# A change to a kernel

A Trainium2 kernel in raw Bass. Each change is traced through the code before it is run; then its result is given, and at the end why.

## The inputs

From the reference program:

~~~python
kernel_name = 'mk_early_fusion_d1_tok_img1024_r4_171921'
~~~

The reference program's inputs, by name, type and shape:

~~~text
x: float32 [16, 3, 112, 112]
txt: float32 [16, 77, 256]
L0_tok_W: float32 [256, 768]
L0_tok_b: float32 [256]
L0_attn_W_attn: float32 [3072, 256]
L0_attn_b_attn: float32 [3072]
L0_attn_W_proj: float32 [256, 1024]
L0_attn_b_proj: float32 [256]
L0_ffn_in_proj_w: float32 [4, 768, 256]
L0_ffn_in_proj_b: float32 [4, 768]
L0_ffn_out_proj_w: float32 [4, 256, 256]
L0_ffn_out_proj_b: float32 [4, 256]
L0_ffn_ln1_w: float32 [4, 256]
L0_ffn_ln1_b: float32 [4, 256]
L0_ffn_lin1_w: float32 [4, 1024, 256]
L0_ffn_lin1_b: float32 [4, 1024]
L0_ffn_lin2_w: float32 [4, 256, 1024]
L0_ffn_lin2_b: float32 [4, 256]
L0_ffn_ln2_w: float32 [4, 256]
L0_ffn_ln2_b: float32 [4, 256]
L0_ffn_gate_w: float32 [4, 256]
L0_ffn_gate_b: float32 [4]
~~~

## The kernel

This version passes the check below. Parts that the changes do not touch are left out, as marked.

~~~python
from contextlib import ExitStack
import concourse.bass as bass
from concourse import mybir
F32 = mybir.dt.float32
F32R = mybir.dt.float32r
U32 = mybir.dt.uint32
ALU = mybir.AluOpType
ACT = mybir.ActivationFunctionType
AX_X = mybir.AxisListType.X
B = 16
T = 126
NI = 49
D = 256
KD = D // 128
NP = 6
H = 16
G = 4
J = H // G
HD = 64
KY = H * HD // 128
ED = D // H
E = 4
K = 2
SLOTS = B * K
DFF = 1024
KF = DFF // 128
BUDGET = 49
EXTRA = 56 - BUDGET
EPS = 1e-5
FULL = 3.0e38
TAKEN = -3.4e38
OFF = 1.0e38
C_ID = 0
C_E16 = C_ID + 128
C_HEAD = C_E16 + B * K
NC = C_HEAD + 2
# ... lines 37 to 42 left out
class Turn:
    def __init__(self, pair, c):
        self.pair, self.c, self.par = pair, c, c % 2
    def n(self, per=1, j=0):
        return self.pair * (2 * per) + (per * self.c + j)
    def halves(self, per, j):
        return self.pair * per + (per * (self.c // 2) + j)
    def back(self, k):
        return Turn(self.pair, self.c - k)
    def first(self):
        return isinstance(self.pair, int) and self.c == 0
def at_least(eng, sem, value):
    if isinstance(value, int) and value <= 0:
        return
    eng.wait_ge(sem, value)
def apart(eng):
    eng.nop(nofuse=True)
class Chain:
    def __init__(self, eng, sem, turn, per):
        self.eng, self.sem, self.turn, self.per, self.j = eng, sem, turn, per, 0
    def __call__(self, ins):
        self.j += 1
        assert self.j <= self.per
        ins.then_inc(self.sem, 1)
        self.eng.wait_ge(self.sem, self.turn.n(self.per, self.j))
        apart(self.eng)
    def end(self):
        assert self.j == self.per, self.j
# ... lines 71 to 77 left out
def pipeline(eng, step, n, depth=3):
    def stages(t):
        return [0 <= t - k < n for k in range(depth)]
    first = depth + 1 + (n - depth - 1) % 2
    for t in range(first):
        step(Turn(0, t), stages(t))
    with eng.Fori(0, (n - first) // 2) as pair:
        for k in range(2):
            step(Turn(pair, first + k), [True] * depth)
    for t in range(n, n + depth - 1):
        step(Turn(0, t), stages(t))
def early_fusion_layer(nc, patches, txt, consts, masks_in, w_tok, b_tok, w_qkv, b_qk, b_v, w_proj, b_proj,
                       w_qk, w_v, w_out, w_l1, w_l2, b_qk_e, b_l1, vec_a, vec_b, gate_w, gate_b, out):
    top = ExitStack()
    with top:
        def sem(name):
            return top.enter_context(nc.semaphore(name))
        def sb(name, shape, dt=F32, ctx=top):
# ... lines 96 to 102 stand in the diff
        va = sb("va", [T, E, NVA])
# ... lines 104 to 109 stand in the diff
        loaded_masks = sem("loaded_masks")
        loaded_tok = sem("loaded_tok")
        loaded_btok = sem("loaded_btok")
        loaded_wqkv = [sem(f"loaded_w{x}") for x in "qkv"]
        loaded_bqk = sem("loaded_bqk")
        loaded_bv = sem("loaded_bv")
# ... lines 116 to 121 stand in the diff
                return sb("attn_" + name, shape, dt, ph)
            masks = s1("masks", [T, NM])
            wtok = s1("wtok", [128, NP, D])
            wqkv = s1("wqkv", [128, KD, 3 * H * HD])
# ... lines 126 to 144 left out
            mv2 = s1("mv2", [T, 2])
            ve2 = s1("ve2", [T, 1])
# ... lines 147 to 159 left out
            att = s1("att", [T, G, J, T])
            nm = s1("nm", [T, G, J])
# ... lines 162 to 167 stand in the diff
            wval_high, wval_low = sem("wval_high"), sem("wval_low")
# ... lines 169 to 173 left out
            set_up, bqs_set, ch_h2 = sem("set_up"), sem("bqs_set"), sem("ch_h2")
# ... lines 175 to 178 left out
            PT_copied, yT_copied = sem("PT_copied"), sem("yT_copied")
# ... lines 180 to 188 stand in the diff
                    def load(a, first=False):
                        if not first:
                            sp.wait_ge(tok_done, a.n(1, -1))
                        sp.dma_start(patch[a.par][:, :, :], patches[a.n()]).then_inc(in_patch[a.par], 16)
                        if not first:
                            sp.wait_ge(hb_done, a.n(1, -1))
                            sp.wait_ge(z_done, a.n(1, -1))
                        sp.dma_start(h[a.par][NI:T, :], txt[a.n()]).then_inc(in_txt[a.par], 16)
                    def load_w(part):
                        cols = slice(part * H * HD, (part + 1) * H * HD)
                        sp.dma_start(wqkv[:, :, cols], w_qkv[:, :, cols]).then_inc(loaded_wqkv[part], 16)
                    load(Turn(0, 0), True)
                    sp.dma_start(wtok[:, :, :], w_tok).then_inc(loaded_tok, 16)
# ... lines 202 to 205 left out
                    sp.dma_start(wproj[:, :, :], w_proj).then_inc(loaded_proj, 16)
# ... lines 207 to 210 left out
                def _(pe):
                    mm = nc.tensor.matmul
# ... lines 213 to 257 left out
                    def scores(c, half):
                        if half == 0:
                            pe.wait_ge(q_copied, c.n(2, 2))
                            pe.wait_ge(k_copied, c.n(2, 2))
                            at_least(pe, y_done, c.n(4, 0))
                            at_least(pe, yT_low, c.n(2, 0))
                        for j in range(J):
                            for q in range(2):
                                rows, chunk = slice(64 * q, 64 * q + 64), half * 4 + j
                                last = mm(heads_ps[half * 2 + q][0:T, j * T:(j + 1) * T], qT[c.par][rows, chunk, :],
                                          kT[c.par][rows, chunk, :], start=True, stop=True)
                                if j == J - 1:
# ... lines 270 to 275 left out
                    def weigh_v(c, g):
                        pe.wait_ge(PT_copied, c.n(4, g + 1))
                        if g == 0:
                            pe.wait_ge(v_copied, c.n(2, 2))
                        for j in range(J):
                            head = g // 2 * 8 + 2 * j + g % 2
# ... lines 282 to 287 stand in the diff
                            c8 = f * 4 + j
                            last = nc.tensor.transpose(heads_ps[2 * f][:, j * T:(j + 1) * T],
                                                       y[:, 2 * c8:2 * c8 + 2, :].rearrange("p a d -> p (a d)"), idT)
                        last.then_inc(yT_done, 1)
                    def project(c, f):
                        pe.wait_ge(yT_low, c.n(2, f + 1))
                        for c8 in range(f * 4, f * 4 + 4):
                            last = three_passes(nc.tensor, x0[0:T, 0:D], (yT_h[:, c8, :], yT_l[:, c8, :]),
                                                (wproj_h[:, c8, :], wproj_l[:, c8, :]), c8 == 0, c8 == KY - 1)
# ... lines 297 to 303 stand in the diff
                            qk_fill(m, 0)
# ... lines 305 to 316 left out
                        if on[1]:
# ... lines 318 to 320 left out
                            mm(x1[0:T, 0:T], masks[:, M_UP:M_UP + T], relu0[:, :],
                               start=True, stop=True).then_inc(ff_done, 1)
                        if on[2]:
                            weigh_v(c, 0)
# ... lines 325 to 330 stand in the diff
                        if on[1]:
                            v_fill(m, 0)
                        if on[2]:
                            transpose_y(c, 0)
                            weigh_v(c, 2)
                            weigh_v(c, 3)
                        if on[1]:
                            v_fill(m, 1)
                        if on[2]:
# ... lines 340 to 348 left out
                        if on[0]:
# ... lines 350 to 363 stand in the diff
                        low_part(v, wtok_l[:, k:k + 2, :], wtok[:, k:k + 2, :], wtok_h[:, k:k + 2, :]).then_inc(wtok_low, 1)
                    dve.wait_ge(loaded_btok, 16)
                    def biased_scores(c, g):
# ... lines 367 to 371 left out
                        v.tensor_tensor(att[:, g, :, :], heads_ps[g][0:T, 0:J * T].rearrange("p (j k) -> p j k", j=J),
                                        bm[c.par][:, :].unsqueeze(1).to_broadcast([T, J, T]), ALU.add).then_inc(ch_c, 1)
# ... lines 374 to 388 left out
                    def outputs_of_heads(c, g):
# ... lines 390 to 393 left out
                        v.reciprocal(rden[:, g, :].unsqueeze(2), got[:, :, HD:HD + 1]).then_inc(ch_c, 1)
                        dve.wait_ge(ch_c, c.n(8, 4 + g + 1))
                        yv = y[:, :, :].rearrange("p (f j q) d -> p f q j d", f=2, q=2)
                        v.tensor_tensor(yv[:, g // 2, g % 2, :, :], got[:, :, 0:HD],
                                        rden[:, g, :].unsqueeze(2).to_broadcast([T, J, HD]),
                                        ALU.mult).then_inc(y_done, 1)
                    def tokens_and_stats(a):
                        link = Chain(dve, ch_a, a, 1)
                        dve.wait_ge(tok_done, a.n(1, 1))
                        at_least(dve, hb_done, a.n(1, -1))
                        v.tensor_tensor(h[a.par][0:NI, :], x0[0:NI, 0:D], btok[:, :], ALU.add).then_inc(h_done, 1)
# ... lines 405 to 415 left out
                    def norm(a):
                        dve.wait_ge(stats_done, a.n(1, 1))
                        dve.wait_ge(rstd_done, a.n(1, 1))
                        at_least(dve, zT_done, a.n())
                        v.tensor_scalar(z[:, :], h[a.par][:, :], mv[:, 0:1], rstd[:, 0:1],
                                        ALU.subtract, ALU.mult).then_inc(z_done, 1)
                    def step(t, on):
                        a, m, c, d = t, t.back(1), t.back(2), t.back(3)
                        link = Chain(dve, ch_t, m, 16)
                        def take(rounds):
                            for r in rounds:
                                src = order if r == 0 else left
                                link(v.max(eight[:, :], src[:, :]))
                                link(v.match_replace(left[:, :], eight[:, :], src[:, :], TAKEN))
                        if on[2]:
                            biased_scores(c, 0)
                            biased_scores(c, 1)
# ... lines 433 to 439 stand in the diff
                            apart(dve)
                            v.bn_stats(st2[:, :], hc).then_inc(ch_h2, 1)
                            dve.wait_ge(ch_h2, d.n(2, 2))
                            apart(dve)
                            v.bn_aggr(mv2[:, :], st2[:, :]).then_inc(h2_done, 1)
# ... lines 445 to 451 left out
                        if on[1]:
# ... lines 453 to 456 left out
                            v.scalar_tensor_tensor(out=relu0[:, :], in0=x1[0:T, 0:T], scalar=0.0,
                                                   in1=masks[:, M_KEEP:M_KEEP + T], op0=ALU.max,
                                                   op1=ALU.mult).then_inc(relu_done, 1)
                            copy_k(m, 1)
                            dve.wait_ge(ff_done, m.n(1, 1))
                            link(v.scalar_tensor_tensor(out=order[:, 0:T], in0=x1[0:T, 0:T], scalar=-1.0,
                                                        in1=masks[:, M_ORDER:M_ORDER + T], op0=ALU.mult, op1=ALU.add))
# ... lines 464 to 466 left out
                        if on[1]:
                            take((0, 1))
# ... lines 469 to 475 stand in the diff
                            outputs_of_heads(c, 2)
                            outputs_of_heads(c, 3)
                        if on[1]:
                            if m.first():
                                dve.wait_ge(loaded_bv, 16)
                        if on[2]:
# ... lines 482 to 488 stand in the diff
                            copy_v(m, 1)
                            take((5, 6))
                            link(v.scalar_tensor_tensor(out=kept[:, :], in0=left[:, 0:T], scalar=TAKEN,
                                                        in1=idT, op0=ALU.is_equal, op1=ALU.max))
                            v.scalar_tensor_tensor(out=pen[:, :], in0=kept[:, :], scalar=OFF,
                                                   in1=masks[:, M_PEN:M_PEN + T], op0=ALU.mult,
                                                   op1=ALU.add).then_inc(ch_h, 1)
                            dve.wait_ge(ch_h, m.n(1, 1))
                            v.scalar_tensor_tensor(out=bm[m.par][:, :], in0=x1[0:T, 0:T], scalar=-1.0,
                                                   in1=pen[:, :], op0=ALU.mult, op1=ALU.add).then_inc(bm_done, 1)
# ... lines 499 to 501 left out
                def _(act):
                    act.dma_start(cst[:, :], consts).then_inc(loaded_const, 16)
                    act.dma_start(btok[:, :], b_tok.partition_broadcast(NI)).then_inc(loaded_btok, 16)
                    act.dma_start(bproj[:, :], b_proj.partition_broadcast(T)).then_inc(loaded_bproj, 16)
# ... lines 506 to 511 left out
                    act.dma_start(bv[:, :], b_v.partition_broadcast(T)).then_inc(loaded_bv, 16)
                    act.wait_ge(loaded_bqk, 16)
                    a.mul(bqs[:, :], bqk[:, 0:8], HD ** -0.5).then_inc(bqs_set, 1)
# ... lines 515 to 528 left out
                    def copy_pt(c, g):
# ... lines 530 to 532 left out
                        a.copy(PT[:, g, :, :].rearrange("p j k -> p (j k)"), heads_ps[g][0:T, 0:J * T]).then_inc(PT_copied, 1)
                    def copy_yt(c, f):
                        act.wait_ge(yT_done, c.n(2, f + 1))
                        if f == 0:
                            at_least(act, proj_done, c.n())
# ... lines 538 to 548 stand in the diff
                            copy_q(m, 0)
# ... lines 550 to 560 left out
                        if on[2]:
                            copy_pt(c, 2)
# ... lines 563 to 568 stand in the diff
                            at_least(act, zT_low, a_.n())
                            a.copy(zT[:, :, :].rearrange("p c k -> p (c k)"), q0[:, 0:KD * T]).then_inc(zT_copied, 1)
                        if a_.first():
                            act.wait_ge(loaded_wqkv[2], 16)
# ... lines 573 to 580 stand in the diff
                    g.memset(half_exp[:, :], -0.5).then_inc(pool_consts, 1)
                    pool.wait_ge(pool_consts, 1)
                    def step(t, on):
                        a, c = t, t.back(2)
                        if on[0]:
# ... lines 586 to 595 left out
                            link = Chain(pool, ch_pa, a, 1)
# ... lines 597 to 601 left out
                            g.tensor_tensor(rstd[:, :], ve[:, :], half_exp[:, :], ALU.pow).then_inc(rstd_done, 1)
                            apart(pool)
                            g.tensor_tensor(h2[:, bass.ds(a.n(), 1), :].rearrange("p a d -> p (a d)"),
                                            h[a.par][:, :], bproj[:, :], ALU.add).then_inc(hb_done, 1)
# ... lines 606 to 609 left out
                            apart(pool)
                            low_part(g, zT_l[:, :, :], zT[:, :, :], zT_h[:, :, :]).then_inc(zT_low, 1)
                            if a.first():
                                pool.wait_ge(wval_high, 1)
                                low_part(g, wval_l[:, :, :], wqkv[:, :, 2 * H * HD:3 * H * HD], wval_h[:, :, :]).then_inc(wval_low, 1)
                            if t.back(1).first():
# ... lines 616 to 622 stand in the diff
                            mr = mr2[:, bass.ds(c.n(), 1), :].rearrange("p a d -> p (a d)")
# ... lines 624 to 630 stand in the diff
                return sb("moe_" + name, shape, dt, ph)
            wqk_s = [s2(f"wqk_s{i}", [128, KD, 2 * D]) for i in range(2)]
            wl1_s = [s2(f"wl1_s{i}", [128, KD, DFF]) for i in range(2)]
            wl2_h, wl2_l = (s2(f"wl2_{x}", [128, KF, E, D], F32R) for x in "hl")
# ... lines 635 to 645 stand in the diff
            idx8 = s2("idx8", [B, 8], U32)
            ex = s2("ex", [B, 8])
            den = s2("den", [B, 1])
# ... lines 649 to 654 stand in the diff
            eV = [s2(f"eV{i}", [T, H, ED + 1]) for i in range(2)]
# ... lines 656 to 658 left out
            enm = s2("enm", [T, G, J])
            eP = s2("eP", [T, G, J, T])
            ePT = s2("ePT", [T, 2, J, T])
            erd = s2("erd", [T, G, J])
            eo = s2("eo", [T, H, ED])
# ... lines 664 to 670 stand in the diff
            bqk_e = s2("bqk_e", [128, 4, E])
            bq_masked = s2("bq_masked", [128, 2, 2, E])
            bl1 = s2("bl1", [128, KF, E])
            hidden = s2("hidden", [128, 4, T])
            hT_h, hT_l = (s2(f"hT_{x}", [128, KF, T], F32R) for x in "hl")
            st1, st2b = s2("st1", [T, 6]), s2("st2b", [T, 6])
# ... lines 677 to 692 stand in the diff
            eS, eMax, eExp, eT, ePTc = sem("eS"), sem("eMax"), sem("eExp"), sem("eT"), sem("ePTc")
# ... lines 694 to 700 left out
            def expert(eng, s):
                return eng.value_load(chosen[0:1, bass.ds(s.n(), 1)], min_val=0, max_val=E - 1)
            def vec_of(table, e, col, n):
                return table[:, bass.ds(e, 1), col:col + n].rearrange("p e n -> p (e n)")
# ... lines 705 to 718 stand in the diff
                            e = expert(sp, a)
                            at_least(sp, qkT_mm, a.n(1, -1))
                            sp.dma_start(wqk_s[a.par][:, :, :], w_qk[bass.ds(e, 1)].rearrange("e p k n -> p (e k) n")
                                         ).then_inc(in_wqk[a.par], 16)
                        if on[2]:
                            e = expert(sp, c)
                            if isinstance(c.pair, int) and c.c < 2:
                                sp.wait_ge(wl2_low_pool, c.c + 1)
                            at_least(sp, l1_mm, c.n(2, -2))
                            sp.dma_start(wl1_s[c.par][:, :, :], w_l1[bass.ds(e, 1)].rearrange("e p k n -> p (e k) n")
                                         ).then_inc(in_wl1[c.par], 16)
                        if on[6] and o.par == 1:
# ... lines 731 to 764 stand in the diff
                        def scores(half):
                            for j in range(J):
                                for r in (2 * half, 2 * half + 1):
                                    rows = slice(32 * r, 32 * r + 32)
                                    last = mm(heads_ps[r][0:T, j * T:(j + 1) * T], eqT[b.par][rows, j % 2, j // 2, :],
# ... lines 770 to 806 left out
                        def linear2(ks):
                            for k in ks:
                                if k % 4 == 0:
                                    pe.wait_ge(hT_low, c.n(2, k // 4 + 1))
                                high, low = (w[:, k, bass.ds(ec, 1), :].rearrange("p e n -> p (e n)") for w in (wl2_h, wl2_l))
                                last = three_passes(nc.tensor, q0[0:T, 0:D], (hT_h[:, k, :], hT_l[:, k, :]), (high, low),
                                                    k == 0, k == KF - 1)
                            if ks[-1] == KF - 1:
                                last.then_inc(l2_mm, 1)
                        if on[0] and a.par == 0:
                            pe.wait_ge(z2_done, a.halves(1, 1))
# ... lines 818 to 873 left out
                        if on[1]:
# ... lines 875 to 880 left out
                            for k in range(KD):
                                last = nc.tensor.transpose(x0[:, k * T:(k + 1) * T],
# ... lines 883 to 889 stand in the diff
                                pe.wait_ge(hT_cp, c.n(2, 2))
                            elif on[0]:
                                pe.wait_ge(v_cp, a.n(1, 1))
                            for k in range(KD):
                                last = mm(q1[0:T, 0:D], oT[:, k, :],
                                          wout[:, k, bass.ds(eb, 1), :].rearrange("p e n -> p (e n)"),
# ... lines 896 to 902 stand in the diff
                    v = nc.vector
# ... lines 904 to 934 stand in the diff
                    v.reciprocal(rde[:, :], den[:, :]).then_inc(ge_v, 1)
                    dve.wait_ge(ge_v, 7)
                    v.tensor_scalar(gk[:, :], ex[:, 0:K], rde[:, 0:1], None, ALU.mult).then_inc(ge_v, 1)
# ... lines 938 to 947 stand in the diff
                        def greatest(r):
                            dve.wait_ge(eS, b.n(4, r + 1))
                            v.tensor_reduce(enm[:, r, :], heads_ps[r][0:T, 0:J * T].rearrange("p (j k) -> p j k", j=J),
# ... lines 951 to 955 left out
                        if on[3]:
# ... lines 957 to 959 left out
                            v.tensor_tensor(r2[:, :], q0[0:T, 0:D], xb[:, :], ALU.add).then_inc(ch2, 1)
                            dve.wait_ge(ch2, d.n(2, 1))
                            apart(dve)
                            v.bn_stats(st2b[:, :], r2[:, :]).then_inc(ch2, 1)
# ... lines 964 to 969 left out
                        if on[0]:
# ... lines 971 to 979 left out
                            v.tensor_tensor(ekT[a.par][:, :, :], x1[:, KD * T:2 * KD * T].rearrange("p (c k) -> p c k", c=KD),
                                            bqk_e[:, 2:4, bass.ds(e, 1)].to_broadcast([128, KD, T]), ALU.add).then_inc(qkT_cp, 1)
# ... lines 982 to 986 left out
                        def copy_pt(r):
                            dve.wait_ge(eT, b.n(4, r + 1))
                            at_least(dve, ePV, b.n(4, 0) if r < 2 else b.n(4, r - 1))
                            v.tensor_copy(ePT[:, r % 2, :, :].rearrange("p j k -> p (j k)"),
                                          heads_ps[r][0:T, 0:J * T]).then_inc(ePTc, 1)
                        def outputs_of_heads(r):
# ... lines 993 to 1000 left out
                            v.tensor_tensor(ov[:, :, r, :, :], got[:, :, :, 0:ED],
                                            erd[:, r, :].rearrange("p (c q) -> p c q", c=2).unsqueeze(3).to_broadcast([T, 2, 2, ED]),
                                            ALU.mult).then_inc(eY, 1)
# ... lines 1004 to 1027 left out
                        if on[0] and a.par == 1:
                            dve.wait_ge(z2T_done, a.halves(1, 1))
                            dve.wait_ge(zb_done, a.n(1, 1))
                            norm2(z2[:, :], a.halves(1, 1) % B).then_inc(z2_done, 1)
                        if on[1]:
# ... lines 1033 to 1035 left out
                            v.tensor_tensor(r1[:, :], q1[0:T, 0:D], zb[b.par][:, :], ALU.add).then_inc(ch1, 1)
                            dve.wait_ge(ch1, b.n(2, 1))
                            apart(dve)
                            v.bn_stats(st1[:, :], r1[:, :]).then_inc(ch1, 1)
# ... lines 1040 to 1043 left out
                            if b.first():
                                dve.wait_ge(ld_vb, 16)
                            dve.wait_ge(r1_done, b.n(1, 1))
                            dve.wait_ge(rs1_done, b.n(1, 1))
                            v.tensor_scalar(r1[:, :], r1[:, :], mv1[:, 0:1], rs1[:, 0:1],
                                            ALU.subtract, ALU.mult).then_inc(ch3, 1)
                            dve.wait_ge(ch3, b.n(2, 1))
                            v.tensor_tensor(r1[:, :], r1[:, :], vec_of(vb, eb, V_W1, D), ALU.mult).then_inc(ch3, 1)
# ... lines 1052 to 1054 left out
                            v.tensor_tensor(x1s[:, :], r1[:, :], vec_of(vb, eb, V_B1, D), ALU.add).then_inc(x1_done, 1)
                    pipeline(dve, step, SLOTS, 4)
                @block.scalar
                def _(act):
                    a_ = nc.scalar
                    for e in range(E):
                        act.dma_start(stage[e].rearrange("p (k n) -> p k n", k=KF), w_l2[:, :, e, :]).then_inc(in_stage[e], 16)
                    act.dma_start(vb[:, :, :], vec_b.partition_broadcast(T)).then_inc(ld_vb, 16)
# ... lines 1063 to 1079 stand in the diff
                            act.wait_ge(z2T_done, a.halves(1, 1))
                            at_least(act, v_mm, a.n())
                            a_.copy(z2T[:, :, :].rearrange("p c k -> p (c k)"), x0[:, 0:KD * T]).then_inc(z2T_copied, 1)
# ... lines 1083 to 1090 left out
                        def hidden_layer(f):
# ... lines 1092 to 1100 left out
                            a_.copy(hT_h[:, 4 * f:4 * f + 4, :], hidden[:, :, :]).then_inc(hT_cp, 1)
# ... lines 1102 to 1104 left out
                        if on[2]:
# ... lines 1106 to 1108 left out
                            a_.copy(x1T[:, :, :].rearrange("p c k -> p (c k)"), x0[:, 0:KD * T]).then_inc(x1T_cp, 1)
# ... lines 1110 to 1115 left out
                        if on[1]:
                            act.wait_ge(oT_done, b.n(1, 1))
                            at_least(act, out_mm, b.n())
                            a_.copy(oT[:, :, :].rearrange("p c k -> p (c k)"), x0[:, 0:KD * T]).then_inc(oT_cp, 1)
# ... lines 1120 to 1122 left out
                    pipeline(act, step, SLOTS)
                @block.gpsimd
                def _(pool):
                    g = nc.gpsimd
                    for e in range(2):
                        pool.wait_ge(wl2_high, e + 1)
# ... lines 1129 to 1135 stand in the diff
                        if on[0]:
                            e = expert(pool, a)
                            pool.wait_ge(z2_done, a.halves(1, 1))
                            at_least(pool, r1_done, a.n(1, -1))
                            apart(pool)
                            g.tensor_tensor(zb[a.par][:, :], z2[:, :], vec_of(va, e, V_OUT, D), ALU.add).then_inc(zb_done, 1)
                        if on[1]:
                            e = expert(pool, b)
                            link = Chain(pool, p1, b, 1)
# ... lines 1145 to 1149 left out
                            g.tensor_tensor(rs1[:, :], ve1[:, :], half_exp[:, :], ALU.pow).then_inc(rs1_done, 1)
# ... lines 1151 to 1154 left out
                        if on[2]:
                            e = expert(pool, c)
                            link = Chain(pool, p2, c, 6)
# ... lines 1158 to 1174 left out
                            g.tensor_tensor(hb, r2[:, :], hb, ALU.add).then_inc(acc_done, 1)
# ... lines 1176 to 1232 left out
~~~

## The check

Each version is built for the chip and then run in the instruction-level simulator with its race detector on. The run must end, and the outputs must be finite and agree with the reference within bounds. A version can fail by a data race, a semaphore race, a deadlock, NaN or inf, wrong values, a read of memory that it has not written, or a refusal by the build. The simulator fills memory that was never written with NaN and refuses most reads of bytes that still belong to an earlier tile.

## Change 1, to the kernel above

~~~diff
--- before.py
+++ after.py
@@ -96,7 +96,6 @@
             return ctx.enter_context(nc.sbuf_tensor(name, shape, dt))
         banks = [top.enter_context(nc.psum_tensor(f"bank{i}", [128, 512], F32)) for i in range(8)]
         heads_ps, q0, q1, x0, x1 = banks[0:4], banks[4], banks[5], banks[6], banks[7]
-        idx_dram = nc.dram_tensor("chosen_experts", [B, K], U32).ap()
         cst = sb("cst", [128, NC])
         wv = sb("wv", [128, KD, E, D])
         wout = sb("wout", [128, KD, E, D])
@@ -104,6 +103,10 @@
         h2 = sb("h2", [T, B, D])
         mr2 = sb("mr2", [T, B, 2])
         half_exp = sb("half_exp", [T, 1])
+        ones = sb("ones", [128, T])
+        mean = sb("mean", [128, KD, B])
+        gw = sb("gw", [128, KD, E])
+        gb = sb("gb", [B, E])
         ident = cst[:, C_ID:C_ID + 128]
         idT = cst[0:T, C_ID:C_ID + T]
         loaded_const = sem("loaded_const")
@@ -116,6 +119,7 @@
         loaded_bproj = sem("loaded_bproj")
         loaded_proj = sem("loaded_proj")
         loaded_experts = sem("loaded_experts")
+        loaded_gate = sem("loaded_gate")
         pool_consts = sem("pool_consts")
         with ExitStack() as ph:
             def s1(name, shape, dt=F32):
@@ -162,6 +166,7 @@
             PT = s1("PT", [T, G, J, T])
             rden = s1("rden", [T, G, J])
             y = s1("y", [T, H, HD])
+            z2 = s1("z2", [T, D])
             yT_h = s1("yT_h", [128, KY, T], F32R)
             yT_l = s1("yT_l", [128, KY, T], F32R)
             wtok_high, wtok_low = sem("wtok_high"), sem("wtok_low")
@@ -180,9 +185,10 @@
             h_done, stats_done, z_done = sem("h_done"), sem("stats_done"), sem("z_done")
             k_copied, v_copied, att_done, y_done = sem("k_copied"), sem("v_copied"), sem("att_done"), sem("y_done")
             relu_done, bm_done, h2_done = sem("relu_done"), sem("bm_done"), sem("h2_done")
-            rstd_done, hb_done, rstd2_done = sem("rstd_done"), sem("hb_done"), sem("rstd2_done")
+            rstd_done, hb_done = sem("rstd_done"), sem("hb_done")
             ch_a, ch_t, ch_c, ch_h = sem("ch_a"), sem("ch_t"), sem("ch_c"), sem("ch_h")
             ch_pa, ch_pc = sem("ch_pa"), sem("ch_pc")
+            z2_set, sum_done, mean_done = sem("z2_set"), sem("sum_done"), sem("mean_done")
             with nc.Block() as block:
                 @block.sync
                 def _(sp):
@@ -282,6 +288,13 @@
                             last = mm(heads_ps[g][0:T, j * (HD + 1):(j + 1) * (HD + 1)], PT[:, g, j, :],
                                       V[c.par][:, head, :], start=True, stop=True)
                         last.then_inc(pv_done, 1)
+                    def sum_tokens(d):
+                        pe.wait_ge(z2_set, d.n(1, 1))
+                        at_least(pe, mean_done, d.n())
+                        for k in range(KD):
+                            last = mm(x1[:, 2 * T + k:2 * T + k + 1], z2[:, k * 128:(k + 1) * 128], ones[0:T, 0:1],
+                                      start=True, stop=True)
+                        last.then_inc(sum_done, 1)
                     def transpose_y(c, f):
                         pe.wait_ge(y_done, c.n(4, 2 * f + 2))
                         for j in range(4):
@@ -297,7 +310,7 @@
                         if f == 1:
                             last.then_inc(proj_done, 1)
                     def step(t, on):
-                        a, m, c = t, t.back(1), t.back(2)
+                        a, m, c, d = t, t.back(1), t.back(2), t.back(3)
                         if on[2]:
                             scores(c, 0)
                         if on[1]:
@@ -325,6 +338,8 @@
                             weigh_v(c, 1)
                         if on[0]:
                             tokens(a)
+                        if on[3]:
+                            sum_tokens(d)
                         if on[2]:
                             transpose_p(c, 2)
                             transpose_p(c, 3)
@@ -350,14 +365,15 @@
                             transpose_z(a)
                         if on[2]:
                             project(c, 1)
-                    pipeline(pe, step, B)
+                    pipeline(pe, step, B, 4)
                 @block.vector
                 def _(dve):
                     v = nc.vector
                     v.memset(order[:, T:T + EXTRA], FULL).then_inc(set_up, 1)
                     for i in range(2):
                         v.memset(V[i][:, :, HD:HD + 1], 1.0).then_inc(set_up, 1)
-                    dve.wait_ge(set_up, 3)
+                    v.memset(ones[:, :], 1.0).then_inc(set_up, 1)
+                    dve.wait_ge(set_up, 4)
                     dve.wait_ge(loaded_tok, 16)
                     for k in range(0, NP, 2):
                         dve.wait_ge(wtok_high, k // 2 + 1)
@@ -433,7 +449,7 @@
                         if on[3]:
                             dve.wait_ge(proj_done, d.n(1, 1))
                             dve.wait_ge(hb_done, d.n(1, 1))
-                            at_least(dve, rstd2_done, d.n())
+                            at_least(dve, z2_set, d.n())
                             hc = h2[:, bass.ds(d.n(), 1), :].rearrange("p a d -> p (a d)")
                             v.tensor_tensor(hc, hc, x0[0:T, 0:D], ALU.add).then_inc(ch_h2, 1)
                             dve.wait_ge(ch_h2, d.n(2, 1))
@@ -469,7 +485,7 @@
                         if on[0]:
                             tokens_and_stats(a)
                         if on[1]:
-                            take((2, 3))
+                            take((2,))
                         if on[0]:
                             norm(a)
                         if on[2]:
@@ -482,7 +498,7 @@
                             low_yt(c, 0)
                         if on[1]:
                             copy_v(m, 0)
-                            take((4,))
+                            take((3, 4))
                         if on[2]:
                             low_yt(c, 1)
                         if on[1]:
@@ -538,11 +554,13 @@
                         a.copy(yT_h[:, 4 * f:4 * f + 4, :].rearrange("p c k -> p (c k)"),
                                heads_ps[2 * f][:, 0:4 * T]).then_inc(yT_copied, 1)
                     def load_experts():
+                        act.dma_start(gw[:, :, :], gate_w).then_inc(loaded_gate, 16)
+                        act.dma_start(gb[:, :], gate_b.partition_broadcast(B)).then_inc(loaded_gate, 16)
                         act.dma_start(va[:, :, :], vec_a.partition_broadcast(T)).then_inc(loaded_experts, 16)
                         act.dma_start(wv[:, :, :, :], w_v).then_inc(loaded_experts, 16)
                         act.dma_start(wout[:, :, :, :], w_out).then_inc(loaded_experts, 16)
                     def step(t, on):
-                        a_, m, c = t, t.back(1), t.back(2)
+                        a_, m, c, d = t, t.back(1), t.back(2), t.back(3)
                         if on[2]:
                             exps(c, 0)
                         if on[1]:
@@ -563,6 +581,9 @@
                             copy_pt(c, 3)
                             copy_yt(c, 0)
                             copy_yt(c, 1)
+                        if on[3]:
+                            act.wait_ge(sum_done, d.n(1, 1))
+                            a.mul(mean[:, :, bass.ds(d.n(), 1)], x1[:, 2 * T:2 * T + KD].unsqueeze(2), 1.0 / T).then_inc(mean_done, 1)
                         if on[0]:
                             act.wait_ge(zT_done, a_.n(1, 1))
                             at_least(act, qkv_done, a_.n(6, 0))
@@ -573,8 +594,9 @@
                             a.copy(wval_h[:, :, :], wqkv[:, :, 2 * H * HD:3 * H * HD]).then_inc(wval_high, 1)
                         if m.first():
                             load_experts()
-                    pipeline(act, step, B)
+                    pipeline(act, step, B, 4)
                     act.wait_ge(loaded_experts, 48)
+                    act.wait_ge(loaded_gate, 32)
                 @block.gpsimd
                 def _(pool):
                     g = nc.gpsimd
@@ -616,7 +638,7 @@
                                 pool.wait_ge(wproj_high, 1)
                                 low_part(g, wproj_l[:, :, :], wproj[:, :, :], wproj_h[:, :, :]).then_inc(wproj_low, 1)
                         if on[2]:
-                            link = Chain(pool, ch_pc, c, 1)
+                            link = Chain(pool, ch_pc, c, 3)
                             pool.wait_ge(h2_done, c.n(1, 1))
                             apart(pool)
                             link(g.tensor_scalar(ve2[:, :], mv2[:, 1:2], EPS, None, ALU.add))
@@ -624,7 +646,13 @@
                             apart(pool)
                             g.tensor_copy(mr[:, 0:1], mv2[:, 0:1])
                             apart(pool)
-                            g.tensor_tensor(mr[:, 1:2], ve2[:, :], half_exp[:, :], ALU.pow).then_inc(rstd2_done, 1)
+                            link(g.tensor_tensor(mr[:, 1:2], ve2[:, :], half_exp[:, :], ALU.pow))
+                            at_least(pool, sum_done, c.n())
+                            apart(pool)
+                            link(g.tensor_tensor(z2[:, :], h2[:, bass.ds(c.n(), 1), :].rearrange("p a d -> p (a d)"),
+                                                 mv2[:, 0:1].to_broadcast([T, D]), ALU.subtract))
+                            g.tensor_tensor(z2[:, :], z2[:, :], mr[:, 1:2].to_broadcast([T, D]), ALU.mult).then_inc(z2_set, 1)
+                            link.end()
                     pipeline(pool, step, B)
         with ExitStack() as ph:
             def s2(name, shape, dt=F32):
@@ -635,11 +663,7 @@
             stage = [w[:, :, :].rearrange("p k n -> p (k n)") for w in wl1_s]
             stage += [s2(f"stage{i}", [128, KF * D])[:, :] for i in range(2)]
             vb = s2("vb", [T, E, NVB])
-            gw = s2("gw", [128, KD, E])
-            gb = s2("gb", [B, E])
-            ones = s2("ones", [128, T])
             z2 = s2("z2", [T, D])
-            mean = s2("mean", [128, KD, B])
             lg = s2("lg", [B, 8])
             top8 = s2("top8", [B, 8])
             ntop = s2("ntop", [B, 1])
@@ -649,6 +673,8 @@
             rde = s2("rde", [B, 1])
             gk = s2("gk", [B, K])
             gd = s2("gd", [B, B, K])
+            idx_f = s2("idx_f", [B, K])
+            idx_diag = s2("idx_diag", [B, B, K])
             chosen = s2("chosen", [1, SLOTS], U32)
             gate = s2("gate", [T, SLOTS])
             z2T = s2("z2T", [128, KD, T])
@@ -664,7 +690,6 @@
             oT = s2("oT", [128, KD, T])
             r1 = s2("r1", [T, D])
             r2 = s2("r2", [T, D])
-            zz = [r1, r2]
             x1s = s2("x1s", [T, D])
             xb = s2("xb", [T, D])
             x1T = s2("x1T", [128, KD, T])
@@ -677,16 +702,15 @@
             mv1, mv2b = s2("mv1", [T, 2]), s2("mv2b", [T, 2])
             ve1, ve2b = s2("ve1", [T, 1]), s2("ve2b", [T, 1])
             rs1, rs2 = s2("rs1", [T, 1]), s2("rs2", [T, 1])
-            ld_bias, ld_gate, ld_vb = sem("ld_bias"), sem("ld_gate"), sem("ld_vb")
+            ld_bias, ld_vb = sem("ld_bias"), sem("ld_vb")
             in_stage = [sem(f"in_stage{i}") for i in range(E)]
             wl2_high, wl2_low_pool, wl2_low_dve = sem("wl2_high"), sem("wl2_low_pool"), sem("wl2_low_dve")
             hidden_done, hT_low = sem("hidden_done"), sem("hT_low")
             in_wqk = [sem(f"in_wqk{i}") for i in range(2)]
             in_wl1 = [sem(f"in_wl1{i}") for i in range(2)]
-            ones_set, ge_z, ge_sum, ge_mean = sem("ones_set"), sem("ge_z"), sem("ge_sum"), sem("ge_mean")
             ge_lg, ge_v, ge_ntop, ge_ex = sem("ge_lg"), sem("ge_v"), sem("ge_ntop"), sem("ge_ex")
             ge_diag, ge_bc, ge_gate, ge_idx = sem("ge_diag"), sem("ge_bc"), sem("ge_gate"), sem("ge_idx")
-            idx_out, idx_in = sem("idx_out"), sem("idx_in")
+            ge_idx_diag, ge_idx_row, idx_in = sem("ge_idx_diag"), sem("ge_idx_row"), sem("idx_in")
             z2_done, z2T_done, z2T_copied = sem("z2_done"), sem("z2T_done"), sem("z2T_copied")
             v_mm, v_cp, zb_done = sem("v_mm"), sem("v_cp"), sem("zb_done")
             qkT_mm, qkT_cp, bq_set = sem("qkT_mm"), sem("qkT_cp"), sem("bq_set")
@@ -705,14 +729,8 @@
             with nc.Block() as block:
                 @block.sync
                 def _(sp):
-                    sp.dma_start(gw[:, :, :], gate_w).then_inc(ld_gate, 16)
-                    sp.dma_start(gb[:, :], gate_b.partition_broadcast(B)).then_inc(ld_gate, 16)
                     sp.dma_start(bqk_e[:, :, :], b_qk_e).then_inc(ld_bias, 16)
                     sp.dma_start(bl1[:, :, :], b_l1).then_inc(ld_bias, 16)
-                    sp.wait_ge(ge_idx, 1)
-                    sp.dma_start(idx_dram, idx8[:, 0:K]).then_inc(idx_out, 16)
-                    sp.wait_ge(idx_out, 16)
-                    sp.dma_start(chosen[:, :], idx_dram.rearrange("b k -> (b k)").unsqueeze(0)).then_inc(idx_in, 16)
                     def step(t, on):
                         a, c, o = t, t.back(2), t.back(6)
                         if on[0]:
@@ -731,34 +749,22 @@
                             sp.wait_ge(acc_done, o.n(1, 1))
                             b = o.halves(1, 0)
                             sp.dma_start(out[b], h2[:, bass.ds(b, 1), :].rearrange("p a d -> p (a d)")).then_inc(stored, 16)
-                    sp.wait_ge(idx_in, 16)
+                    sp.wait_ge(idx_in, 1)
                     pipeline(sp, step, SLOTS, 7)
                     sp.wait_ge(stored, 16 * B)
                 @block.tensor
                 def _(pe):
                     mm = nc.tensor.matmul
-                    pe.wait_ge(ones_set, 1)
-                    def sums(b):
-                        pe.wait_ge(ge_z, b.n(1, 1))
-                        at_least(pe, ge_mean, b.n(1, -1))
-                        for c in range(KD):
-                            last = mm((x0, x1)[b.par][:, c:c + 1], zz[b.par][:, c * 128:(c + 1) * 128], ones[0:T, 0:1],
-                                      start=True, stop=True)
-                        last.then_inc(ge_sum, 1)
-                    for k in range(2):
-                        sums(Turn(0, k))
-                    with pe.Fori(0, B // 2 - 1) as pair:
-                        for k in range(2):
-                            sums(Turn(pair, 2 + k))
-                    pe.wait_ge(ge_mean, B)
-                    pe.wait_ge(ld_gate, 32)
                     for c in range(KD):
                         last = mm(x0[0:B, 0:E], mean[:, c, :], gw[:, c, :], start=(c == 0), stop=(c == KD - 1))
                     last.then_inc(ge_lg, 1)
+                    pe.wait_ge(ge_idx_diag, 1)
+                    mm(x0[0:1, 2 * T:2 * T + SLOTS], ones[0:B, 0:1], idx_diag[:, :, :].rearrange("p b k -> p (b k)"),
+                       start=True, stop=True).then_inc(ge_idx_row, 1)
                     pe.wait_ge(ge_diag, 1)
                     mm(x1[0:T, 0:SLOTS], ones[0:B, :], gd[:, :, :].rearrange("p b k -> p (b k)"),
                        start=True, stop=True).then_inc(ge_bc, 1)
-                    pe.wait_ge(idx_in, 16)
+                    pe.wait_ge(idx_in, 1)
                     pe.wait_ge(ge_gate, 1)
                     def step(t, on):
                         a, b, c = t, t.back(1), t.back(2)
@@ -883,7 +889,7 @@
                                                            eo[:, 8 * k:8 * k + 8, :].rearrange("p h d -> p (h d)"), idT)
                             last.then_inc(oT_done, 1)
                         if on[2]:
-                            linear2(range(2, 4))
+                            linear2(range(2, 5))
                         if on[1]:
                             pe.wait_ge(oT_cp, b.n(1, 1))
                             if on[2]:
@@ -896,7 +902,7 @@
                                           start=(k == 0), stop=(k == KD - 1))
                             last.then_inc(out_mm, 1)
                         if on[2]:
-                            linear2(range(4, KF))
+                            linear2(range(5, KF))
                     pipeline(pe, step, SLOTS)
                 @block.vector
                 def _(dve):
@@ -904,31 +910,26 @@
                     v.memset(lg[:, :], -FULL).then_inc(ge_v, 1)
                     for i in range(2):
                         v.memset(eV[i][:, :, ED:ED + 1], 1.0).then_inc(ge_v, 1)
-                    v.memset(ones[:, :], 1.0).then_inc(ones_set, 1)
                     def norm2(dst, b):
                         mr = mr2[:, bass.ds(b, 1), :].rearrange("p a d -> p (a d)")
                         return v.tensor_scalar(dst, h2[:, bass.ds(b, 1), :].rearrange("p a d -> p (a d)"),
                                                mr[:, 0:1], mr[:, 1:2], ALU.subtract, ALU.mult)
-                    for i in range(2):
-                        norm2(zz[i][:, :], i).then_inc(ge_z, 1)
-                    with dve.Fori(0, B // 2 - 1) as pair:
-                        for k in range(2):
-                            b = Turn(pair, 2 + k)
-                            dve.wait_ge(ge_sum, b.n(1, -1))
-                            norm2(zz[k][:, :], b.n()).then_inc(ge_z, 1)
-                    dve.wait_ge(ld_bias, 32)
-                    for q in range(2):
-                        v.tensor_scalar(bq_masked[:, q, :, :], bqk_e[:, 0:2, :], cst[:, C_HEAD + q:C_HEAD + q + 1], None,
-                                        ALU.mult).then_inc(bq_set, 1)
+                    norm2(z2[:, :], 0).then_inc(z2_done, 1)
                     dve.wait_ge(ge_lg, 1)
                     dve.wait_ge(ge_v, 3)
-                    dve.wait_ge(ld_gate, 32)
                     v.tensor_tensor(lg[:, 0:E], x0[0:B, 0:E], gb[:, :], ALU.add).then_inc(ge_v, 1)
                     dve.wait_ge(ge_v, 4)
                     v.max(top8[:, :], lg[:, :]).then_inc(ge_v, 1)
                     dve.wait_ge(ge_v, 5)
                     v.max_index(idx8[:, :], top8[:, :], lg[:, :]).then_inc(ge_idx, 1)
                     v.tensor_scalar(ntop[:, :], top8[:, 0:1], -1.0, None, ALU.mult).then_inc(ge_ntop, 1)
+                    dve.wait_ge(ge_idx, 1)
+                    v.tensor_copy(idx_f[:, :], idx8[:, 0:K]).then_inc(ge_idx, 1)
+                    dve.wait_ge(ge_idx, 2)
+                    v.tensor_tensor(idx_diag[:, :, :], cst[0:B, C_E16:C_E16 + B * K].rearrange("p (b k) -> p b k", k=K),
+                                    idx_f[:, :].unsqueeze(1).to_broadcast([B, B, K]), ALU.mult).then_inc(ge_idx_diag, 1)
+                    dve.wait_ge(ge_idx_row, 1)
+                    v.tensor_copy(chosen[:, :], x0[0:1, 2 * T:2 * T + SLOTS]).then_inc(idx_in, 1)
                     dve.wait_ge(ge_ex, 1)
                     v.tensor_reduce(den[:, :], ex[:, :], AX_X, ALU.add).then_inc(ge_v, 1)
                     dve.wait_ge(ge_v, 6)
@@ -938,10 +939,13 @@
                     dve.wait_ge(ge_v, 8)
                     v.tensor_tensor(gd[:, :, :], cst[0:B, C_E16:C_E16 + B * K].rearrange("p (b k) -> p b k", k=K),
                                     gk[:, :].unsqueeze(1).to_broadcast([B, B, K]), ALU.mult).then_inc(ge_diag, 1)
-                    norm2(z2[:, :], 0).then_inc(z2_done, 1)
                     dve.wait_ge(ge_bc, 1)
                     v.tensor_copy(gate[:, :], x1[0:T, 0:SLOTS]).then_inc(ge_gate, 1)
-                    dve.wait_ge(idx_in, 16)
+                    dve.wait_ge(idx_in, 1)
+                    dve.wait_ge(ld_bias, 32)
+                    for q in range(2):
+                        v.tensor_scalar(bq_masked[:, q, :, :], bqk_e[:, 0:2, :], cst[:, C_HEAD + q:C_HEAD + q + 1], None,
+                                        ALU.mult).then_inc(bq_set, 1)
                     dve.wait_ge(bq_set, 2)
                     def step(t, on):
                         a, b, c, d = t, t.back(1), t.back(2), t.back(3)
@@ -1063,17 +1067,12 @@
                     def high_weights(e):
                         act.wait_ge(in_stage[e], 16)
                         a_.copy(wl2_h[:, :, e, :], stage[e].rearrange("p (k n) -> p k n", k=KF)).then_inc(wl2_high, 1)
-                    with act.Fori(0, B // 2) as pair:
-                        for k in range(2):
-                            b = Turn(pair, k)
-                            act.wait_ge(ge_sum, b.n(1, 1))
-                            a_.mul(mean[:, :, bass.ds(b.n(), 1)], (x0, x1)[k][:, 0:KD].unsqueeze(2), 1.0 / T).then_inc(ge_mean, 1)
                     act.wait_ge(ge_ntop, 1)
                     a_.activation(ex[:, :], top8[:, :], ACT.Exp, bias=ntop[:, 0:1]).then_inc(ge_ex, 1)
                     high_weights(0)
                     high_weights(1)
                     act.wait_ge(ld_bias, 32)
-                    act.wait_ge(idx_in, 16)
+                    act.wait_ge(idx_in, 1)
                     def step(t, on):
                         a, b, c = t, t.back(1), t.back(2)
                         if on[0] and a.par == 0:
@@ -1129,7 +1128,7 @@
                         low_part(g, wl2_l[:, :, e, :], stage[e].rearrange("p (k n) -> p k n", k=KF),
                                  wl2_h[:, :, e, :]).then_inc(wl2_low_pool, 1)
                     pool.wait_ge(ge_gate, 1)
-                    pool.wait_ge(idx_in, 16)
+                    pool.wait_ge(idx_in, 1)
                     pool.wait_ge(ld_vb, 16)
                     def step(t, on):
                         a, b, c = t, t.back(1), t.back(2)
~~~

### Trace

1. The hunks in order.
- Persistent memory: `idx_dram` goes, and `ones`, `mean`, `gw`, `gb` and `loaded_gate` move to the outer scope.
- Phase 1: new `z2`; `z2_set`, `sum_done`, `mean_done` replace `rstd2_done`.
- PE: new `sum_tokens(d)` writes bank `x1` columns 252 and 253; depth 3 becomes 4.
- DVE: a `ones` memset, `set_up` 4, a wait on `z2_set`, and `take` rounds regrouped.
- ACT: gate loads, a `mean` write per image, depth 4, wait `loaded_gate` 32.
- Pool: the `ch_pc` chain grows to 3; two ops build `z2`.
- Phase 2: the gating sums and `zz` go; `idx_f`, `idx_diag`, `ge_idx_diag`, `ge_idx_row` appear; `idx_in` becomes 1; `linear2` splits at 5.

2. Trip counts. With n=16 and depth 4, `first` = 5 + (11 % 2) = 6, the loop makes 5 pairs, and the tail is t=16, 17, 18. Pool keeps depth 3: `first` = 4, six pairs, tail 16 and 17. PE and ACT meet d = 0 at t=3 and d = 15 at t=18; Pool makes c = 15 at t=17. All make 16 visits.

3. Pool chain. `link` is called for `ve2`, for the pow and for the subtract: three calls, so `link.end()` holds. The multiply reads `z2` after the wait on `ch_pc` value 3(c+1), and reads `mr[:, 1:2]` after the second link. The operands are all SBUF, so GpSimd is allowed them.

4. Can `mv2` change under the subtract? DVE overwrites it for image d only after `at_least(dve, z2_set, d.n())`, which counts all earlier images. `z2` itself is rewritten only after `at_least(pool, sum_done, c.n())`. At c=3 this asks for three sums, so image 2 has been read.

5. Does the new ring deadlock? At PE step t the sum of image t-3 waits for `z2_set` t-2, from Pool step t-1. That needs `h2_done` of t-3, issued early in DVE step t once `proj_done` of t-3 (end of PE step t-1) is in. It also needs Pool's wait for the sum of image t-4, in PE step t-1. DVE's `norm(t)` needs `rstd_done` from Pool step t, which follows Pool step t-1; that part needs no PE work after the sum of step t. The three-step lag leads backward everywhere. In the tail, Pool t=17 needs `sum_done` 15, made at PE t=17 from `z2` of image 14 (Pool t=16). PE t=18 takes image 15. No cycle in the printed lines.

6. `ones` before the first sum: DVE's memset is covered by `set_up` 4, DVE later raises `h2_done`, Pool raises `z2_set`, and PE waits on that. The path is closed.

7. Bank `x1`, data. The sum writes columns 252..253; the kinship product occupies 0..125 on T partitions. `start=True` clears `has_written` bits over the bank but not data (the Trainium skill, PSUM page), and no accumulation group is seen open there: `ff` is a single matmul with both flags. The later `bm` read of `x1[0:T, 0:T]` still finds its values.

8. Bank `x1`, simultaneous access. The `bm` read follows `outputs_of_heads(c, 3)`, whose `pv_done` comes from `weigh_v(c, 3)`, issued after the sum on PE. Matmuls complete in order, so this read is behind the sum. The read into `order` is different: it waits on `ff_done`, and PE goes on to `weigh_v(c,0)`, `weigh_v(c,1)`, `tokens(a)` and the sum. No printed line makes the sum wait for the `order` read. In time, `order` starts right after `ff_done`, while PE has eight head products and the whole token projection first. An overlap is unlikely though not excluded; the columns are disjoint, and the waits inside `tokens` are left out.

9. ACT's `mean` read of `x1` against PE's next writes. The next sum waits on `mean_done`. The next kinship product needs `zT` of that image, so it follows `zT_copied`, which ACT issues after the `mean` op in a strict FIFO. At t=16 the product is for m=15, whose `zT_copied` was raised in ACT step 15, after `mean` of image 12; the `mean` of image 13 in step 16 comes after the sum that follows the product. ACT's `mean` read and DVE's `bm` read of the same bank have no printed order between them. On silicon two readers of one bank and quadrant collide if simultaneous; the bytes differ and both are reads, so it is no conflict over data.

10. `mean` shapes: the source is [128, 2, 1], the destination `mean[:, :, ds]` is [128, 2, 1]. Scale 1/T follows a sum over T partitions. Sixteen columns are all written, before the block ends and phase 2 reads them.

11. Rounds: (0,1), (2), (3,4), (5,6) are still seven rounds, 14 links; with `order` and `kept` that is 16, matching `Chain(dve, ch_t, m, 16)`.

12. Removed waits in phase 2. `ld_gate` is replaced by `loaded_gate` 32 at the end of ACT's first block. `ge_mean` B is replaced by the block's end. The old `ones_set` goes with its memset. `norm2(z2, 0)` reads only `h2` and `mr2` from phase 1, and the next write of `z2` waits for `z2T_done` and `zb_done`.

13. Index path. `idx8` becomes fp32 in `idx_f` after `ge_idx` 1, then is multiplied by the diagonal after `ge_idx` 2. PE forms [1, 32] from `ones[0:B, 0:1]` and `idx_diag`; one non-zero term per column, values 0..3, exact. Columns 252..283 of `x0` fit in 512, and PE's wait on `ge_idx_diag` places it after DVE's read of `x0[0:B, 0:E]`. `tensor_copy` to U32 `chosen` reads PSUM and writes SBUF, legal on VectorE. Every waiter now uses `idx_in` 1. Next writes of `x0` by PE wait on `idx_in`.

14. Could PE and DVE block each other there? PE: `ge_lg`, `ge_idx_diag`, then `ge_diag`. DVE: `ge_idx_diag`, wait `ge_idx_row`, then `ge_ex`, `ge_diag`. ACT's `ge_ex` needs only `ge_ntop`, issued earlier. The orders agree.

15. `linear2(range(2, 5))` now waits for `hT_low` 2 before the out projection. The waited chain must not include `out_mm`. PE already needed `hT_cp` 2 before that projection; the line raising `hT_low` is left out, and DVE's `out_mm` consumer stands late in its step. No printed line closes a cycle. k=2..4 then 5..7, after k=0 and 1, covers all eight.

16. Space: phase 1 grows by 1024 bytes for `z2` plus about 680 for the moved tensors; the total cannot be formed from the printed lines.

17. Weighing. Data paths, counts and the new ring close. The riskiest new access is the sum's write in bank `x1` beside DVE's `order` read; bytes are disjoint, and the `bm` read is held by `pv_done`. That bank sharing is the main way to fail, as a data race; a hidden `hT_low` placement comes second. The forecast is a pass.

Verdict before the run: it passes the check (chance of passing: 66 in 100).

### Result

The version failed with a data race.

~~~text
PsumBankConflict: PSUM bank conflict (core 0): PE WRITE(bank7) and the earlier DVE READ(bank7) both use PSUM bank 7, partitions 0-31, and nothing orders them: the earlier instruction is DVE instruction #98 and engine PE is only synchronized with DVE instructions through #96.
Prior Instruction I-1900 : DVE TensorScalarPtr wait:S[ff_done]>=3 out=[dt.float32@attn_order_set:[[133, 126], [1, 126]]] in=[dt.float32@bank7_set:[[512, 126], [1, 126]], -1, dt.float32@attn_masks_set+252:[[504, 126], [1, 126]]] op0=AluOpType.mult reverse0=False op1=AluOpType.add reverse1=False apply_transpose=False is_tensor_scalar_addr=False is_scalar_tensor_tensor=True is_tensor_tensor_scan=False negate_second_output=False  update:S[ch_t]++1
Current Instruction I-497 :  PE Matmult wait:S[z2_set]>=1 out=[dt.float32@bank7_set+252:[[512, 128], [1, 1]]] in=[dt.float32@ones_set:[[126, 126], [1, 1]], dt.float32@attn_z2_set:[[256, 126], [1, 128]]] start_tensor_calc=True stop_tensor_calc=True tile_size=(128, 128) tile_position=(0, 0) 
~~~

## Trying a fix

Step 8 found it: PE's first sum, held by `z2_set` 1, writes `bank7` (`x1`); DVE #98, the `order` read at `ff_done` 3, lies beyond #96. PE needs that read's `ch_t` increment, only while image m exists. Step 9's two readers need `mean_done` before `bm`.

~~~diff
--- before.py
+++ after.py
@@ -340,4 +340,6 @@
                             tokens(a)
                         if on[3]:
+                            if on[1]:
+                                pe.wait_ge(ch_t, m.n(16, 1))
                             sum_tokens(d)
                         if on[2]:
@@ -511,4 +513,6 @@
                                                    op1=ALU.add).then_inc(ch_h, 1)
                             dve.wait_ge(ch_h, m.n(1, 1))
+                            if on[3]:
+                                dve.wait_ge(mean_done, d.n(1, 1))
                             v.scalar_tensor_tensor(out=bm[m.par][:, :], in0=x1[0:T, 0:T], scalar=-1.0,
                                                    in1=pen[:, :], op0=ALU.mult, op1=ALU.add).then_inc(bm_done, 1)
~~~

The `order` read is the first of 16 links, so count 16m+1 proves it finished before the sum. The guard drops the wait at t=17 and 18, where it could never be met. DVE waits for `mean` only after both `low_yt` calls, so no printed ring closes. Left-out DVE waits before `order`, and the earlier `hT_low` wait in phase 2, remain the risks; a pass is more likely. Chance of passing: 80 in 100.

The patched version passed the check.

The run confirms that the two added waits together pass; it tested neither alone, and the patched version was not run on a chip. The `ch_t` wait cures the reported pair by ordering it. The `mean_done` wait orders ACT's and DVE's reads of `x1`, a pair that the message does not name. The overlaps that it excludes, of the sum with the `order` read and of `mean` with the `bm` read, are the ones that must not occur. Given up: what stands behind the sum in PE's queue, and behind the `bm` read in DVE's, now waits too. The sum keeps its columns.

## Why change 1 failed

The PSUM page of the Trainium skill decides the case: two engines must be kept apart by bank × quadrant, so disjoint columns are no protection. Before the change, the printed lines show no PE write to `x1` between the `ff_done` matmul and the `order` read.

On a chip, the PSUM page says that a simultaneous PE write and DVE read give `PSUM_COLLISION` and wrong data. Whether these two ever overlap in time was not run.

The trace in hindsight. Step 8 wrote "No printed line makes the sum wait for the `order` read", then set it aside because an overlap seemed unlikely and "the columns are disjoint". Neither is an ordering. Its third ground, the left-out waits inside `tokens`, could have hidden one, but the message shows that nothing there ordered the pair. Step 17 repeated the error with "bytes are disjoint".

Step 9 rightly wrote that ACT's `mean` read and DVE's `bm` read collide if simultaneous, but was wrong to close the pair as "no conflict over data". The PSUM page measures that colliding readers mostly get wrong data, reads against reads included. In the failing version nothing printed orders the two: both follow the sum, on different engines.

To carry over. When a change places a small result in spare columns of a PSUM bank already in use, every access by another engine to that bank and quadrant, reads included, must be ordered against the new write and the new read. A chain of existing waits is enough, as `pv_done` is for the sum and the `bm` read. Disjoint columns and a long time gap are not an order.
